# A change to a kernel

A Trainium2 kernel in raw Bass. Each change is traced through the code before it is run; then its result is given, and at the end why.

## The inputs

The reference program's inputs, by name, type and shape:

~~~text
x: float32 [8, 512, 256]
ctx_1024: float32 [8, 1601, 256]
L0_attn_past_kv: float32 [16, 16, 16]
L0_attn_W_qkv: float32 [256, 768]
L0_attn_gn_weight: float32 [16]
L0_attn_gn_bias: float32 [16]
L0_xattn_Wq: float32 [256, 256]
L0_xattn_bq: float32 [256]
L0_xattn_Wk: float32 [256, 256]
L0_xattn_bk: float32 [256]
L0_xattn_Wv: float32 [256, 256]
L0_xattn_bv: float32 [256]
L0_xattn_Wo: float32 [256, 256]
L0_xattn_bo: float32 [256]
L0_ffn_gate_w: float32 [8, 256]
L0_ffn_lb_bias: float32 [8]
L0_ffn_expert_gate_w: float32 [8, 128, 256]
L0_ffn_expert_up_w: float32 [8, 128, 256]
L0_ffn_expert_down_w: float32 [8, 256, 128]
L0_ffn_shared_gate_w: float32 [256, 256]
L0_ffn_shared_up_w: float32 [256, 256]
L0_ffn_shared_down_w: float32 [256, 256]
~~~

## The kernel

This version passes the check below. Parts that the changes do not touch are left out, as marked.

~~~python
from contextlib import ExitStack
import numpy as np
import concourse.bass as bass
from concourse import mybir
F32 = mybir.dt.float32
BF16 = mybir.dt.bfloat16
F32R = mybir.dt.float32r
ALU = mybir.AluOpType
ACT = mybir.ActivationFunctionType
AX = mybir.AxisListType
P = 128
B, T, D, H = 8, 512, 256, 16
HD = D // H
TT = T // P
KT = D // P
HT = P // HD
NT = B * TT
S = 1601
SC = -(-S // P)
# ... lines 20 to 23 left out
SPLIT_PASSES = ((1, 0), (0, 1), (0, 0))
# ... lines 25 to 34 left out
def retention(nc, x_all, ln2, io, cross_inputs):
    with ExitStack() as ctx:
        def sb(name, shape, dt=F32):
            return ctx.enter_context(nc.sbuf_tensor(name, shape, dt))
        def sem(name):
            return ctx.enter_context(nc.semaphore(name))
        ps = ctx.enter_context(nc.psum_tensor("r_ps", [P, 8, 512], F32))
        ident = sb("r_ident", [P, P])
# ... lines 43 to 56 left out
        xnT = [sb(f"r_xnT{part}", [P, KT, T], F32R) for part in ("_rounded", "_rest")]
# ... lines 58 to 81 left out
        x_loaded, consts = sem("x_loaded"), sem("r_consts")
        filled, drained_v, drained_a = sem("r_filled"), sem("r_drained_v"), sem("r_drained_a")
        rounded, chunk_stats = sem("r_rounded"), sem("r_chunk_stats")
# ... lines 85 to 94 left out
        def wait_drained(engine, b, upto):
# ... lines 96 to 99 left out
            if by_act:
                engine.wait_ge(drained_a, b * R_ACT + n)
            else:
                engine.wait_ge(drained_v, b * R_VEC + (KT + n))
        block = ctx.enter_context(nc.Block())
        @block.sync
        def _(sp):
            sp.dma_start(x_all[:, 0:TT, :], io["x"][0].rearrange("(n p) d -> p n d", p=P)).then_inc(x_loaded, 16)
            sp.dma_start(ident[:], io["ident"]).then_inc(ident_loaded, 16)
            sp.dma_start(wqkv[:], io["wqkv"].rearrange("(k p) n -> p k n", p=P)).then_inc(rw_loaded, 16)
            for t, name in ((kscale, "kscale"), (qdecay, "qdecay"), (headmask, "headmask"),
                            (blockmask, "blockmask"), (chunkdecay, "chunkdecay"), (meanw, "meanw"),
                            (decay, "decay"), (past, "past"), (gw, "gw"), (gb, "gb")):
                sp.dma_start(t[:], io[name]).then_inc(consts, 16)
            for b in range(1, B):
                sp.wait_ge(x_loaded, 16 * b)
                sp.dma_start(x_all[:, b * TT:(b + 1) * TT, :],
                             io["x"][b].rearrange("(n p) d -> p n d", p=P)).then_inc(x_loaded, 16)
            cross_inputs.load(sp, io)
        @block.tensor
        def _(pe):
# ... lines 121 to 142 left out
            def product(out_, lhs, rhs):
                for n, (l, r) in enumerate(SPLIT_PASSES):
                    for kk in range(KT):
                        m = pe.matmul(out_, lhs(l, kk), rhs(r, kk), start=n == 0 and kk == 0,
                                      stop=n == len(SPLIT_PASSES) - 1 and kk == KT - 1)
                return m
            def batch(b, last=False):
# ... lines 150 to 157 left out
                for part in range(2):
                    if part and not first:
                        stats(b - 1)
                    for f in range(KT):
                        product(ps[:, bank(), :],
                                lambda l, kk: w_parts[l][:, kk, part * D + f * P:part * D + (f + 1) * P],
                                lambda r, kk: xnT[r][:, kk, :]).then_inc(filled, 1)
                for c in range(TT):
# ... lines 166 to 168 left out
                    if c == 0:
                        pe.wait_ge(drained_a, b * R_ACT + 2 * KT)
# ... lines 171 to 173 left out
                def scores(c):
                    banks = [bank() for _ in range(TT)]
                    for f in range(KT):
                        if c == 0:
                            pe.wait_ge(q_wide, b * KT * HPAIR + (f + 1) * HPAIR)
                        for i, o in enumerate(banks):
                            rows = slice(32 * i, 32 * (i + 1))
# ... lines 181 to 227 left out
            pe.wait_ge(consts, 16 * NCONST)
# ... lines 229 to 236 left out
        def _(act):
# ... lines 238 to 243 left out
            def keep(b, k, dst):
                nc.scalar.activation(dst, read(b, k), ACT.Copy).then_inc(drained_a, 1)
            def widen(b, f):
                act.wait_ge(drained_a, b * R_ACT + (f + 1))
# ... lines 248 to 250 left out
            def round_rows(b, k):
                for f in range(KT):
                    nc.scalar.activation(xnT[0][:, f, :], read(b, k + f), ACT.Copy).then_inc(rounded, 1)
            def keep_out(b, k, c):
                nc.scalar.activation(rT[:, c].rearrange("p f t -> p (f t)"), read(b, k)[:, 0:D],
                                     ACT.Copy).then_inc(drained_a, 1)
# ... lines 257 to 279 left out
            nc.scalar.activation(w_parts[0][:], wqkv[:], ACT.Copy).then_inc(rw_rounded, 1)
            round_rows(0, -KT)
            act.wait_ge(consts, 16 * NCONST)
# ... lines 283 to 289 left out
        def _(pool):
# ... lines 291 to 293 left out
            nc.gpsimd.tensor_tensor(w_parts[1][:], wqkv[:], w_parts[0][:], ALU.subtract).then_inc(rw_split, 1)
            pool.wait_ge(consts, 16 * NCONST)
            def decay_q(b):
                pool.wait_ge(drained_a, b * R_ACT + KT)
# ... lines 298 to 301 left out
            def group_norm(b):
                pool.wait_ge(affine_ready, b + 1)
                nc.gpsimd.tensor_tensor(pool_carrier[:], ga[:], gbm[:], ALU.add)
                for f in range(KT):
                    nc.gpsimd.tensor_scalar(y[:, f, :].rearrange("p (c t) -> p c t", c=TT), rT[:, :, f, :], ga[:, f:f + 1], gbm[:, f:f + 1],
                                            ALU.mult, ALU.add).then_inc(y_ready, 1)
# ... lines 308 to 313 left out
        def _(dve):
# ... lines 315 to 322 left out
            def row_moments(b):
# ... lines 324 to 330 left out
                nc.vector.tensor_scalar(var[:], lmv[:, :, 1], EPS, None, ALU.add).then_inc(var_ready, 1)
# ... lines 332 to 341 left out
            def second_moments(b):
                for half in range(2):
                    dve.wait_ge(y_filled, b * 2 + (half + 1))
                    xb = x_all[:, bass.ds(b * TT + 2 * half, 2), :]
                    nc.vector.tensor_tensor(xb, xb, ps[:, Y_BANKS[half], :].rearrange("p (t d) -> p t d", t=2),
                                            ALU.add).then_inc(x1_ready, 1)
# ... lines 348 to 355 left out
            def batch_moments(chunks):
# ... lines 357 to 360 left out
                nc.vector.scalar_tensor_tensor(out=rs2[:, 1:2], in0=rmv[:, 0:1], scalar=rmv[:, 0:1],
                                               in1=rmv[:, 1:2], op0=ALU.mult, op1=ALU.add).then_inc(stats_ready, 1)
            def batch_variance(b):
# ... lines 364 to 367 left out
                nc.vector.tensor_copy(var[:], rmv[:, 1:2].broadcast_to([P, TT])).then_inc(var_ready, 1)
            def batch_affine(n):
# ... lines 370 to 373 left out
                nc.vector.tensor_tensor(gbm[:], gb[:], gbm[:], ALU.subtract).then_inc(affine_ready, 1)
            def keep_xnT(rows, f, o):
                dve.wait_ge(rounded, rows * KT + (f + 1))
                nc.vector.tensor_tensor(xnT[1][:, f, :], ps[:, o, :], xnT[0][:, f, :],
                                        ALU.subtract).then_inc(drained_v, 1)
            def batch(b, roots, first=False, last=False):
# ... lines 380 to 390 left out
                for c in range(TT):
                    o = item()
                    nc.vector.tensor_tensor(kd[:, c, :], ps[:, o, 0:D], kscale[:], ALU.mult)
                    nc.vector.tensor_copy(vz[:, c, :, 0:4:3, :], ps[:, o, D:2 * D].rearrange(
                        "p (h x d) -> p h x d", x=2, d=HD)).then_inc(drained_v, 1)
# ... lines 396 to 403 left out
                def states(c):
                    for f in range(KT):
# ... lines 406 to 409 left out
                        else:
                            link(nc.vector.tensor_tensor(stmp[:], ps[:, o, 0:P], blockmask[:], ALU.mult))
                            nc.vector.scalar_tensor_tensor(out=state[:, c + 1, f, :], in0=state[:, c, f, :],
                                                           scalar=chunkdecay[:, f:f + 1], in1=stmp[:],
                                                           op0=ALU.mult, op1=ALU.add).then_inc(drained_v, 1)
                            dve.wait_ge(drained_v, b * R_VEC + (KT + r_drains(False, k[0])))
                def output(c):
                    assert items[k[0]] == "out"
                    k[0] += 1
                    dve.wait_ge(drained_a, b * R_ACT + r_drains(True, k[0], items))
# ... lines 420 to 448 left out
            dve.wait_ge(consts, 16 * NCONST)
# ... lines 450 to 471 left out
G = 4
GH = H // G
# ... lines 474 to 476 left out
XR = NB * HD
MR = 2
ROWS = 64
PAIRS = GH // 2
FULL = S // 512
TAIL_AT = FULL * 512 - 1
TAIL = S - TAIL_AT
W_BANKS = 4
S_BANKS = 3
PIECE = 256
K_COLS = [(i * PIECE, w) for i, w in enumerate(widths(S, PIECE))]
Q_COLS = [(i * PIECE, w) for i, w in enumerate(widths(T, PIECE))]
NQ, NK = len(Q_COLS), len(K_COLS)
SPLITS = KT * NQ + KT * NK
WHOLE = 4
# ... lines 492 to 497 stand in the diff
    for pair in range(PAIRS):
        out += [("max", g, pair, half, t, i) for t in range(TT) for i in range(FULL) for half in range(2)]
        out += [("tails", g, pair, half) for half in range(2)]
    return out
def q_pieces():
    return [("q", f, i) for f in range(KT) for i in range(NQ)]
# ... lines 504 to 510 stand in the diff
        for c, item in zip(chunks, items):
            at[g][c].append(item)
    others = [c for c in range(SC) if c not in (NORM_CHUNK, SHIFT_CHUNK)]
    if prev:
        spread(0, (NORM_CHUNK, 4, 5, 7, 8), [("norm", G - 1), ("oT", 0), ("oT", 1), ("wo", 0), ("wo", 1)])
    for g in range(1, G):
        at[g][NORM_CHUNK].append(("norm", g - 1))
    for g in range(G):
        if g < G - 1 or following:
# ... lines 520 to 529 stand in the diff
    second = [[[] for _ in range(SC)] for _ in range(G)]
    early = 2 * 2 * AHEAD
    for g in range(G):
        if g < G - 1 or following:
            todo = maxima_items((g + 1) % G)
            if prev or g:
                todo = todo[early:]
            for c in range(SC - AHEAD):
                n = 2 * -(-len(todo) // (2 * (SC - AHEAD - c)))
                first[g][c] += todo[0:2]
                second[g][c] += todo[2:n]
                todo = todo[n:]
            assert not todo
        if g < G - 2 or following:
            todo = maxima_items((g + 2) % G)[:early]
            for c in range(SC - AHEAD, SC):
                first[g][c] += todo[0:2]
                second[g][c] += todo[2:4]
                todo = todo[4:]
    pieces = pieces_of(prev, following)
    return [[(first[g][c], pieces[g][c], second[g][c]) for c in range(SC)] for g in range(G)]
# ... lines 551 to 558 stand in the diff
    return out + [("shift", 0)]
def drains(items, by_act):
    return sum((item[0] in BY_ACT) == by_act for item in items)
PLANS = [work_of(b > 0, b < B - 1) for b in range(B)]
PROLOGUE = prologue_items()
END = [("norm", G - 1), ("oT", 0), ("oT", 1), ("wo", 0), ("wo", 1)]
# ... lines 565 to 567 left out
CHUNKS = SC * G
LEADER, TRAILER = -1, B
# ... lines 570 to 574 left out
def done(b, item):
    return NTH[index_of(b, item)]
def split_no(b, kind, f, i):
    if b == 0:
        ahead = {"q": NK + f * NQ, "k": f * (NK + KT * NQ)}
    else:
        ahead = {"q": f * NQ, "k": KT * NQ + f * NK}
    return b * SPLITS + ahead[kind] + i
class Stats:
    def __init__(self, nc, ctx):
        self.bst = ctx.enter_context(nc.sbuf_tensor("f_bst", [P, NT, 6], F32))
        self.mv = ctx.enter_context(nc.sbuf_tensor("f_mv", [P, NT, 2], F32))
        self.rows = (B - 1) * TT
class CrossInputs:
    def __init__(self, nc, ctx):
        def sb(name, shape):
            return ctx.enter_context(nc.sbuf_tensor(name, shape, F32))
# ... lines 592 to 601 stand in the diff
        self.consts, self.ctx_loaded = sem("x_consts"), sem("ctx_loaded")
        self.ones_set, self.zero_set, self.vst_set = sem("ones_set"), sem("zero_set"), sem("vst_set")
# ... lines 604 to 612 stand in the diff
        pool.memset(self.zero[:], 0.0).then_inc(self.zero_set, 1)
        pool.memset(self.ones(), 1.0).then_inc(self.ones_set, 1)
# ... lines 615 to 621 stand in the diff
            return ctx.enter_context(nc.sbuf_tensor(name, shape, dt))
        def sem(name):
# ... lines 624 to 641 stand in the diff
        xn, xnT = o_all, oT
        mx = sb("x_mx", [P, GH, TT, FULL + 1])
        mparts = sb("x_mparts", [P, TT, GH, MR], F32R)
        mrows = sb("x_mrows", [GH * MR, T], F32R)
        rden = sb("x_rden", [P, TT, GH])
        k_dram = nc.dram_tensor("k_parts", [B, KT, 2, P, S], F32, kind="Internal").ap()
        q_dram = nc.dram_tensor("q_parts", [B, KT, 2, P, T], F32, kind="Internal").ap()
        pv_zeroed, identr_ready, ones_loaded = sem("pv_zeroed"), sem("identr_ready"), sem("ones_loaded")
        ones_set, zero_set, vst_set = given.ones_set, given.zero_set, given.vst_set
        filled, drained_v, drained_a = sem("w_filled"), sem("w_drained_v"), sem("w_drained_a")
        s_filled, exp_done, pv_used = sem("s_filled"), sem("exp_done"), sem("pv_used")
        pv_evac = sem("pv_evac")
        xn_ready, m_loaded = sem("x_xn_ready"), sem("m_loaded")
# ... lines 655 to 660 stand in the diff
        MLOADS = 16 * GH
        KQ = 16 * 2 * NB * 2
        def split(engine, ops, dst, n, count, w):
            engine.wait_ge(drained_a, count)
            whole = rest[:, n % WHOLE, 0:w]
            ops.tensor_tensor(dst(0), whole, zero[:].broadcast_to([P, w]), ALU.add).then_inc(split_step, 1)
            engine.wait_ge(split_step, n + 1)
            ops.tensor_tensor(dst(1), whole, dst(0), ALU.subtract).then_inc(split_done, 1)
            engine.wait_ge(split_done, n + 1)
        def split_q(engine, ops, b, f, i, count):
# ... lines 671 to 694 stand in the diff
                    if "k" in which:
                        sp.wait_ge(k_spilled[f], b * 16 + 16)
                    if f == 0 and "q" in which:
                        sp.wait_ge(q_spilled, b * 16 + 16)
                for name, dst, src, parts in (("q", qst[g], q_dram, QPARTS), ("k", kst[g], k_dram, KPARTS)):
                    for half in range(2 if name in which else 0):
                        for n, part in enumerate(parts):
                            at = half * ROWS + n * HD
                            rows = src[b, f, part, lo:lo + GH * HD, :].rearrange("(j h d) c -> h d j c", h=2, d=HD)
                            sp.dma_start(dst[at:at + HD, :, :].bitcast(F32), rows[half]).then_inc(kq_loaded[g], 16)
            def attended(b, g):
                sp.wait_ge(s_filled, GH * (b * CHUNKS + (g + 1) * SC))
            def load_shift(g, count):
                sp.wait_ge(drained_a, count)
                for j in range(GH):
                    at = (j % 2) * ROWS + XR
                    sp.dma_start(qst[g][at:at + MR, j // 2, :].bitcast(F32),
                                 mrows[j * MR:(j + 1) * MR, :].bitcast(F32)).then_inc(m_loaded, 16)
            sp.wait_ge(ones_set, 1)
            for g in range(G):
                for half in range(2):
                    at = half * ROWS + XR
                    sp.dma_start(kst[g][at:at + MR, :, :].bitcast(F32), ones).then_inc(ones_loaded, 16)
            spill_k(0, 0)
            load_group(0, 0, "k")
            spill_q(0)
# ... lines 721 to 735 stand in the diff
                    load_group(b, G - 1)
                for g in range(G):
                    if following and g > 1:
                        attended(b, g - 1)
                        load_group(b + 1, g - 1)
                    if g < G - 1 or following:
                        load_shift((g + 1) % G, done(b, ("shift", (g + 1) % G)))
                    if following and g == 1:
                        spill_q(b + 1)
                        spill_k(b + 1, 0)
                        load_group(b + 1, 0)
                    if following and g == 2:
                        spill_k(b + 1, 1)
# ... lines 749 to 754 stand in the diff
                                 kst[g][rows, pair, TAIL_AT:S], start=True, stop=True)
            def fill(b, n, g=0):
                item = STREAM[n]
                kind = item[0]
                if n >= W_BANKS:
                    pe.wait_ge(drained_a if STREAM[n - W_BANKS][0] in BY_ACT else drained_v, NTH[n - W_BANKS])
                o = ps[:, WORK + n % W_BANKS, :]
                if kind == "xnT":
                    pe.wait_ge(xn_ready, b + 2)
                    for t in range(TT):
                        m = pe.transpose(o[:, t * P:(t + 1) * P], xn[:, t, item[1] * P:(item[1] + 1) * P], ident[:])
                elif kind == "q":
                    _, f, i = item
                    pe.wait_ge(drained_a, done(b, ("xnT", 1)))
                    c, w = Q_COLS[i]
                    for kk in range(KT):
                        m = pe.matmul(o[:, 0:w], wq[:, kk, f * P:(f + 1) * P], xnT[:, kk, c:c + w],
# ... lines 772 to 789 stand in the diff
                        pe.wait_ge(kq_loaded[mg], KQ * (1 if b < 0 else b + 1 + (mg <= g)))
                    rows = slice(half * ROWS, half * ROWS + XR)
                    m = pe.matmul(o, qst[mg][rows, pair, t * P:(t + 1) * P], kst[mg][rows, pair, i * 512:(i + 1) * 512],
                                  start=True, stop=True)
                elif kind == "tails":
                    _, mg, pair, half = item
# ... lines 796 to 802 left out
                elif kind == "shift":
                    pe.wait_ge(drained_v, done(b, ("tails", item[1], PAIRS - 1, 1)))
# ... lines 805 to 808 left out
                elif kind == "norm":
                    pe.wait_ge(pv_evac, b * G + g)
                    for t in range(TT):
                        m = pe.transpose(o[:, t * P:(t + 1) * P], ou[:, t * P:(t + 1) * P], ident[:])
                elif kind == "oT":
                    pe.wait_ge(drained_v, done(b, ("norm", G - 1)))
                    for t in range(TT):
                        m = pe.transpose(o[:, t * P:(t + 1) * P], o_all[:, t, item[1] * P:(item[1] + 1) * P],
                                         ident[:])
                elif kind == "wo":
                    pe.wait_ge(drained_a, done(b, ("oT", 1)))
                    for half in range(2):
                        t = 2 * item[1] + half
                        for kk in range(KT):
                            m = pe.matmul(o[:, half * D:(half + 1) * D], oT[:, kk, t * P:(t + 1) * P], wo[:, kk, :],
                                          start=kk == 0, stop=kk == KT - 1)
                m.then_inc(filled, 1)
            def values(b, g, q):
                if q == 0:
                    if b or g:
# ... lines 829 to 835 stand in the diff
                for j in range(GH):
                    slot = (GH * x + issued(j)) % (2 * GH)
                    m = pe.matmul(ps[32 * j:32 * j + HD + 1, PV, :], vst[g][0:w, q, j, :],
                                  probs[0:w, slot, :], start=q == 0, stop=q == SC - 1)
                m.then_inc(pv_used, 1)
            def issued(j):
                return 2 * (j // 2) + (1 - j % 2)
            def scores(b, g, c, pair):
                w = min(P, S - c * P)
                for h in (1, 0):
                    n = GH * (b * CHUNKS + g * SC + c) + issued(2 * pair + h)
                    if n >= S_BANKS:
                        pe.wait_ge(exp_done, n - S_BANKS + 1)
                    rows = slice(h * ROWS, h * ROWS + XR + MR)
                    pe.matmul(ps[0:w, n % S_BANKS, :], kst[g][rows, pair, c * P:c * P + w],
                              qst[g][rows, pair, :], start=True, stop=True).then_inc(s_filled, 1)
# ... lines 852 to 863 left out
            for b in range(B):
                for g in range(G):
                    pe.wait_ge(m_loaded, MLOADS * (b * G + g + 1))
                    for c in range(SC):
# ... lines 868 to 874 left out
                        elif b or g:
                            values(b - (g == 0), (g - 1) % G, SC - 1)
            values(B - 1, G - 1, SC - 1)
# ... lines 878 to 881 left out
        def _(act):
            def drain(b, n, g=0):
# ... lines 884 to 886 left out
                if kind == "q":
                    _, f, i = item
                    keep_whole(o, bq[:, f:f + 1], split_no(b + 1, "q", f, i), Q_COLS[i][1], n)
                elif kind == "k":
                    _, f, i = item
                    keep_whole(o, bk[:, f:f + 1], split_no(b + 1, "k", f, i), K_COLS[i][1], n)
# ... lines 893 to 902 stand in the diff
                    act.wait_ge(filled, n + 1)
                    nc.scalar.activation(xnT[:, item[1], :], o, ACT.Copy).then_inc(drained_a, 1)
                elif kind == "oT":
                    act.wait_ge(filled, n + 1)
                    nc.scalar.activation(oT[:, item[1], :], o, ACT.Copy).then_inc(drained_a, 1)
                elif kind == "shift":
                    if b >= 0:
                        act.wait_ge(m_loaded, (b * G + g + 1) * MLOADS)
                    act.wait_ge(filled, n + 1)
                    nc.scalar.activation(mrows[:], o[0:GH * MR, :], ACT.Copy).then_inc(drained_a, 1)
            def keep_whole(o, bias, i, w, n):
# ... lines 914 to 924 stand in the diff
            n = len(PROLOGUE)
            for b in range(B):
                for g in range(G):
                    for c in range(SC):
                        w = min(P, S - c * P)
                        for pair in range(2):
                            x = b * CHUNKS + g * SC + c
                            for s in range(GH * x + 2 * pair, GH * x + 2 * pair + 2):
# ... lines 933 to 935 left out
                                nc.scalar.activation(probs[0:w, s % (2 * GH), :], ps[0:w, s % S_BANKS, :],
                                                     ACT.Exp, scale=HD ** -0.5).then_inc(exp_done, 1)
                            if c == 1 and pair == 0 and (b or g):
                                if b and g == 0:
                                    act.wait_ge(drained_v, done(b - 1, ("norm", G - 2)))
                                elif b and g == 1:
                                    act.wait_ge(drained_v, done(b, ("norm", G - 1)))
                                elif g >= 2:
                                    act.wait_ge(drained_v, done(b, ("norm", g - 2)))
                                evacuate(b * G + g)
                            for item in [item for part in PLANS[b][g][c][2 * pair:2 * pair + 2] for item in part]:
# ... lines 947 to 949 left out
            act.wait_ge(drained_v, done(B - 1, ("norm", G - 2)))
            evacuate(B * G)
            for n in range(STARTS[-1], len(STREAM)):
                if STREAM[n][0] in BY_ACT:
                    drain(TRAILER, n)
# ... lines 955 to 967 stand in the diff
                nc.gpsimd.tensor_tensor(xb, xb, bo[:].unsqueeze(1).broadcast_to([P, TT, D]), ALU.add).then_inc(biased, 1)
# ... lines 969 to 979 stand in the diff
                if b:
# ... lines 981 to 993 stand in the diff
        @block.vector
        def _(dve):
            steps = [0]
            def link(ins):
                steps[0] += 1
                ins.then_inc(link_x, 1)
                dve.wait_ge(link_x, steps[0])
            def normalise(b):
                for t in range(TT):
                    row = b * TT + t
                    ins = nc.vector.tensor_scalar(xn[:, t, :], x_all[:, row, :], ln2[:, row, 0:1], ln2[:, row, 1:2],
                                                  ALU.subtract, ALU.mult)
                ins.then_inc(xn_ready, 1)
            def drain(b, n, g=0):
# ... lines 1008 to 1011 left out
                if kind == "max":
                    _, _, pair, half, t, i = item
                    nc.vector.tensor_reduce(out=mx[:, 2 * pair + half, t, i:i + 1], in_=o, axis=AX.X,
                                            op=ALU.max).then_inc(drained_v, 1)
                elif kind == "tails":
                    _, _, pair, half = item
# ... lines 1018 to 1024 left out
                elif kind == "norm":
                    lo = item[1] * GH * HD
                    if item[1] == 0 and b < B - 1:
                        dve.wait_ge(drained_a, done(b, ("xnT", 1)))
# ... lines 1029 to 1034 left out
                elif kind == "wo":
# ... lines 1036 to 1038 left out
                    nc.vector.tensor_tensor(xb, xb, o.rearrange("p (n d) -> p n d", n=2), ALU.add).then_inc(drained_v, 1)
            def shift_of(last, o, b, g):
# ... lines 1041 to 1044 left out
                if b >= 0:
                    dve.wait_ge(drained_a, done(b - 1, ("shift", 0)) if g == 0 else done(b, ("shift", g)))
                link(nc.vector.tensor_copy(mparts[:, :, :, 0], negm))
                nc.vector.tensor_tensor(mparts[:, :, :, 1], negm, mparts[:, :, :, 0],
                                        ALU.subtract).then_inc(drained_v, 1)
            def attended_moments():
                dve.wait_ge(drained_v, done(B - 1, ("wo", 1)))
                for t in range(stats.rows):
                    ins = nc.vector.bn_stats(stats.bst[:, t, :], x_all[:, t, :])
                link(ins)
# ... lines 1055 to 1060 stand in the diff
            dve.wait_ge(zero_set, 1)
            for n, item in enumerate(PROLOGUE):
                if item[0] == "q":
                    split_q(dve, nc.vector, 0, item[1], item[2], NTH[n])
                elif item[0] == "k" and item[1] == 0:
                    split_k(dve, nc.vector, 0, item[1], item[2], NTH[n])
                elif item[0] not in BY_ACT:
                    drain(LEADER, n)
            n = len(PROLOGUE)
            for b in range(B):
                for g in range(G):
                    for c in range(SC):
                        if g == 0 and c == 7 and b < B - 1:
                            dve.wait_ge(drained_a, done(b, ("oT", 1)) if b else done(LEADER, ("xnT", 1)))
                            normalise(b + 1)
                        for item in [item for part in PLANS[b][g][c] for item in part]:
# ... lines 1077 to 1107 left out
def feed_forward(nc, x_all, stats, io, out, rows):
    with ExitStack() as ctx:
        def sb(name, shape, dt=F32):
            return ctx.enter_context(nc.sbuf_tensor(name, shape, dt))
        def sem(name):
            return ctx.enter_context(nc.semaphore(name))
# ... lines 1114 to 1116 left out
        ident = sb("f_ident", [P, P])
# ... lines 1118 to 1133 left out
        shift = sb("f_shift", [P, NT])
        xn = sb("f_xn", [P, NT, D])
        xnT = sb("f_xnT", [P, KT, NT * P])
# ... lines 1137 to 1176 left out
        first_consts, consts, stored, link_f = sem("f_first_consts"), sem("f_consts"), sem("f_stored"), sem("f_link")
# ... lines 1178 to 1203 left out
        def at_least(engine, semaphore, count):
            if count > 0:
                engine.wait_ge(semaphore, count)
# ... lines 1207 to 1210 left out
        def wait_rows(engine, n):
            if n in BY_SCALAR:
                engine.wait_ge(xn_scaled, (BY_SCALAR.index(n) + 1) * TT)
            else:
                engine.wait_ge(xn_ready, by_vector.index(n) + 1)
        block = ctx.enter_context(nc.Block())
        @block.sync
        def _(sp):
            sp.dma_start(ident[:], io["ident"]).then_inc(first_consts, 16)
            sp.dma_start(gate_w[:], io["gate_w"].rearrange("(k p) n -> p k n", p=P)).then_inc(first_consts, 16)
            for t, name in ((lb, "lb"), (ones, "ones"), (upper, "upper"), (tile_at, "tile_at"), (tile_no, "tile_no"),
                            (place_no, "place_no"), (token_no, "token_no"), (token_tile, "token_tile")):
                sp.dma_start(t[:], io[name]).then_inc(consts, 16)
            for t, name in ((wg, "wg"), (wu, "wu")):
                sp.dma_start(t[:], io[name][:, E * P:].rearrange("(k p) n -> p k n", p=P)).then_inc(ws_loaded, 16)
            sp.dma_start(wd[:], io["wd"][E * P:].rearrange("(k p) n -> p k n", p=P)).then_inc(ws_loaded, 16)
            for n, name in enumerate(("wg", "wu")):
                sp.dma_start(egu[:, :, n, :], io[name][:, 0:E * P].rearrange("(k p) n -> p k n", p=P)).then_inc(w_loaded, 16)
            sp.dma_start(ed[:], io["wd"][0:E * P].rearrange("(k p) n -> p k n", p=P)).then_inc(w_loaded, 16)
# ... lines 1230 to 1247 left out
        def _(pe):
# ... lines 1249 to 1286 left out
            def gate_up(n, j):
                number = n * SH + j
                cols = slice(n * T, (n + 1) * T)
# ... lines 1290 to 1338 left out
            def turn_hid(q):
# ... lines 1340 to 1343 left out
                pe.transpose(ps[:, UP, 0:P], e_hid[:, q % 2, :], ident[:]).then_inc(eT_filled, 1)
# ... lines 1345 to 1362 left out
            pe.wait_ge(consts, 16 * NCONST)
# ... lines 1364 to 1374 left out
            at = {}
# ... lines 1376 to 1402 left out
        def _(act):
# ... lines 1404 to 1411 left out
            def keep_logitsT(h):
                act.wait_ge(logitsT_filled, h + 1)
                at_least(act, logits_filled, h)
                nc.scalar.activation(logitsT[:], ps[:, GATE, :], ACT.Copy).then_inc(logitsT_kept, 1)
            def keep_turned(n):
                for f in range(KT):
                    act.wait_ge(turned, n * KT + f + 1)
                    nc.scalar.activation(xnT[:, f, n * T:(n + 1) * T], ps[:, turn_bank(n) + f, :],
                                         ACT.Copy).then_inc(xnT_kept, 1)
# ... lines 1421 to 1428 left out
            def keep_xT(q):
                act.wait_ge(xT_filled, q + 1)
                at_least(act, gu_filled, q - 1)
                nc.scalar.activation(xT[:, q % 2, :], ps[:, MISC + q % 2, 0:D], ACT.Copy).then_inc(xT_kept, 1)
# ... lines 1433 to 1436 left out
            def keep_y(q):
# ... lines 1438 to 1441 left out
                nc.scalar.activation(yt[:, k % Y_SLOTS, i, :], ps[:, DOWN + q % 2, 0:D], ACT.Copy).then_inc(y_kept, 1)
# ... lines 1443 to 1469 left out
        def _(pool):
# ... lines 1471 to 1495 left out
        def _(dve):
# ... lines 1497 to 1508 left out
            def guard(n):
                nc.vector.tensor_scalar(mv[:, ROOTS[n], 1], mv[:, ROOTS[n], 1], EPS, None, ALU.add).then_inc(var_ready, 1)
# ... lines 1511 to 1534 left out
            def add_down(n):
                for half in range(2):
# ... lines 1537 to 1542 left out
                    nc.vector.tensor_tensor(xb, xb, ps[:, DOWN + half, :].rearrange("p (t d) -> p t d", t=2),
                                            ALU.add).then_inc(down_drained, 1)
# ... lines 1545 to 1724 left out
def build(nc, io, out, stage=3):
    with ExitStack() as ctx:
# ... lines 1727 to 1729 left out
        rows = Rows(nc)
# ... lines 1731 to 1737 left out
        else:
            with nc.semaphore("dbg") as dbg, nc.Block() as block:
                @block.sync
                def _(sp):
# ... lines 1742 to 1771 left out
def kernel(**inputs):
# ... lines 1773 to 1775 left out
    def rows(v):
# ... lines 1777 to 1801 left out
    io = {}
    for name in arrays:
        arrays[name] = np.ascontiguousarray(arrays[name])
        io[name] = nc.dram_tensor("in_" + name, arrays[name].shape,
# ... lines 1806 to 1810 left out
~~~

## The check

Each version is built for the chip and then run in the instruction-level simulator with its race detector on. The run must end, and the outputs must be finite and agree with the reference within bounds. A version can fail by a data race, a semaphore race, a deadlock, NaN or inf, wrong values, a read of memory that it has not written, or a refusal by the build. The simulator fills memory that was never written with NaN and refuses most reads of bytes that still belong to an earlier tile.

## Change 1, to the kernel above

~~~diff
--- before.py
+++ after.py
@@ -492,6 +492,9 @@
 AHEAD = 4
 NORM_CHUNK, SHIFT_CHUNK = 2, SC - 3
 NEGM_AT = 320
+V_IN_K = SC - 8
+PLACES = 3
+V_ORDER = list(range(V_IN_K, SC)) + list(range(V_IN_K))
 BY_ACT = ("xnT", "q", "k", "v", "shift", "oT")
 def maxima_items(g):
     out = []
@@ -504,7 +507,7 @@
 def k_pieces(f):
     return [("k", f, i) for i in range(NK)]
 def v_pieces():
-    return [("v", c) for c in range(SC)]
+    return [("v", c) for c in V_ORDER]
 def pieces_of(prev, following):
     at = [[[] for _ in range(SC)] for _ in range(G)]
     def spread(g, chunks, items):
@@ -520,10 +523,10 @@
             at[g][SHIFT_CHUNK].append(("shift", (g + 1) % G))
     if following:
         q, k, v = q_pieces(), [k_pieces(f) for f in range(KT)], v_pieces()
-        spread(0, (6, 9, 11, 12), [v[0], ("xnT", 0), ("xnT", 1), q[0]])
-        spread(1, others, q[1:4] + k[0] + v[1:2])
-        spread(2, others, k[1] + v[2:6])
-        spread(3, others, v[6:13])
+        spread(0, (9, 11, 12), [("xnT", 0), ("xnT", 1), q[0]])
+        spread(1, others, q[1:4] + k[0])
+        spread(2, others, k[1] + v[0:4])
+        spread(3, others, v[4:13])
     return at
 def work_of(prev, following):
     first = [[[] for _ in range(SC)] for _ in range(G)]
@@ -551,8 +554,9 @@
 def order(plan):
     return [item for group in plan for chunk in group for part in chunk for item in part]
 def prologue_items():
-    out = k_pieces(0) + [("xnT", f) for f in range(KT)] + q_pieces() + v_pieces()
-    todo, late = maxima_items(0), k_pieces(1)
+    v = v_pieces()
+    out = k_pieces(0) + [("xnT", f) for f in range(KT)] + q_pieces() + k_pieces(1) + v[:SC - V_IN_K]
+    todo, late = maxima_items(0), v[SC - V_IN_K:]
     while todo:
         out += todo[:6] + late[:1]
         todo, late = todo[6:], late[1:]
@@ -592,10 +596,11 @@
         def sem(name):
             return ctx.enter_context(nc.semaphore(name))
         self.ident = sb("x_ident", [P, P])
-        self.wq, self.wk, self.wv, self.wo = (sb("x_w" + n, [P, KT, D]) for n in "qkvo")
+        self.wq, self.wo = (sb("x_w" + n, [P, KT, D]) for n in "qo")
         self.bq, self.bk = sb("x_bq", [P, KT]), sb("x_bk", [P, KT])
         self.bv, self.bo = sb("x_bv", [P, D]), sb("x_bo", [P, D])
-        self.ctxT = sb("x_ctxT", [P, KT, S])
+        self.kp = sb("x_kp", [P, KT, S])
+        self.rest = sb("x_rest", [P, WHOLE, PIECE])
         self.vst = [sb(f"x_vst{g}", [P, SC, GH, HD + 1]) for g in range(G)]
         self.probs = sb("x_probs", [P, 2 * GH, T])
         self.zero = sb("x_zero", [P, 1])
@@ -604,9 +609,11 @@
     def load(self, sp, io):
         for t, name in ((self.ident, "ident"), (self.bq, "bq"), (self.bk, "bk"), (self.bv, "bv"), (self.bo, "bo")):
             sp.dma_start(t[:], io[name]).then_inc(self.consts, 16)
-        for t, name in ((self.wq, "wq"), (self.wk, "wk"), (self.wv, "wv"), (self.wo, "wo")):
-            sp.dma_start(t[:], io[name].rearrange("(k p) n -> p k n", p=P)).then_inc(self.consts, 16)
+        for t, name in ((self.wq[:], "wq"), (self.whole(0), "wk"), (self.whole(1), "wv"), (self.wo[:], "wo")):
+            sp.dma_start(t, io[name].rearrange("(k p) n -> p k n", p=P)).then_inc(self.consts, 16)
         self.load_ctx(sp, io, 0)
+    def whole(self, n):
+        return self.rest[:, KT * n:KT * (n + 1), :]
     def ones(self):
         return self.probs[0:MR].rearrange("p s t -> p (s t)")[:, 0:PAIRS * S].rearrange("p (j c) -> p j c", j=PAIRS)
     def preset(self, pool):
@@ -615,7 +622,7 @@
         for v in self.vst:
             pool.memset(v[:], 1.0).then_inc(self.vst_set, 1)
     def load_ctx(self, sp, io, b):
-        sp.dma_start(self.ctxT[:], io["ctxT"][b].rearrange("(k p) c -> p k c", p=P)).then_inc(self.ctx_loaded, 16)
+        sp.dma_start(self.kp[:], io["ctxT"][b].rearrange("(k p) c -> p k c", p=P)).then_inc(self.ctx_loaded, 16)
 def cross_attention(nc, x_all, ln2, io, given, stats):
     with ExitStack() as ctx:
         def sb(name, shape, dt=F32):
@@ -624,18 +631,19 @@
             return ctx.enter_context(nc.semaphore(name))
         ps = ctx.enter_context(nc.psum_tensor("x_ps", [P, 8, 512], F32))
         PV, WORK = S_BANKS, S_BANKS + 1
-        ident, ctxT = given.ident, given.ctxT
-        wq, wk, wv, wo = given.wq, given.wk, given.wv, given.wo
+        ident, kp, rest = given.ident, given.kp, given.rest
+        ctx_parts, wk_parts, wv_parts = ([sb(f"x_{name}_{part}", [P, KT, n], F32R) for part in ("rounded", "left")]
+                                         for name, n in (("ctx", S), ("wk", D), ("wv", D)))
+        wq, wo = given.wq, given.wo
         bq, bk, bv, bo = given.bq, given.bk, given.bv, given.bo
         consts, ctx_loaded = given.consts, given.ctx_loaded
         identr = sb("x_identr", [P, P], F32R)
         kst = [sb(f"x_kst{g}", [P, PAIRS, S], F32R) for g in range(G)]
         qst = [sb(f"x_qst{g}", [P, PAIRS, T], F32R) for g in range(G)]
-        v_all = sb("x_v_all", [P, SC, D])
-        kp = sb("x_kp", [P, 2, S], F32R)
         vst, probs, zero, ones = given.vst, given.probs, given.zero, given.ones()
-        qp = sb("x_qp", [P, KT, 2, T], F32R)
-        rest = sb("x_rest", [P, WHOLE, PIECE])
+        qp = sb("x_qp", [P, KT, 2, T])
+        v_in_k = kp[:].rearrange("p j c -> p (j c)")[:, 0:V_IN_K * D].rearrange("p (c d) -> p c d", d=D)
+        v_in_q = qp[:].rearrange("p k j t -> p (k j t)").rearrange("p (c d) -> p c d", d=D)
         ou = sb("x_ou", [P, T])
         o_all = sb("x_o_all", [P, TT, D])
         oT = sb("x_oT", [P, KT, T])
@@ -655,6 +663,8 @@
         split_step, split_done = sem("split_step"), sem("split_done")
         q_spilled, k_spilled = sem("q_spilled"), [sem(f"k_spilled{f}") for f in range(KT)]
         v_ready, biased = sem("v_ready"), sem("biased")
+        w_rounded, w_split = sem("xw_rounded"), sem("xw_split")
+        ctx_rounded, ctx_split = sem("ctx_rounded"), sem("ctx_split")
         kq_loaded = [sem(f"kq_loaded{g}") for g in range(G)]
         link_x = sem("x_link")
         NCONST = 9
@@ -671,24 +681,24 @@
             if b:
                 engine.wait_ge(q_spilled, b * 16)
             c, w = Q_COLS[i]
-            split(engine, ops, lambda j: qp[:, f, j, c:c + w], split_no(b, "q", f, i), count, w)
+            split(engine, ops, lambda j: qp[:, f, j, c:c + w].bitcast(F32R), split_no(b, "q", f, i), count, w)
         def split_k(engine, ops, b, f, i, count):
             c, w = K_COLS[i]
             if f:
                 engine.wait_ge(k_spilled[0], b * 16 + 16)
-            elif b:
-                engine.wait_ge(k_spilled[1], b * 16)
-            split(engine, ops, lambda j: kp[:, j, c:c + w], split_no(b, "k", f, i), count, w)
+            else:
+                engine.wait_ge(ctx_split, (b + 1) * NK)
+            split(engine, ops, lambda j: kp[:, j, c:c + w].bitcast(F32R), split_no(b, "k", f, i), count, w)
         block = ctx.enter_context(nc.Block())
         @block.sync
         def _(sp):
             def spill_q(b):
                 sp.wait_ge(split_done, split_no(b, "q", KT - 1, NQ - 1) + 1)
                 sp.dma_start(q_dram[b].rearrange("k j p t -> p (k j) t"),
-                             qp[:].bitcast(F32).rearrange("p k j t -> p (k j) t")).then_inc(q_spilled, 16)
+                             qp[:].rearrange("p k j t -> p (k j) t")).then_inc(q_spilled, 16)
             def spill_k(b, f):
                 sp.wait_ge(split_done, split_no(b, "k", f, NK - 1) + 1)
-                sp.dma_start(k_dram[b, f].rearrange("j p t -> p j t"), kp[:].bitcast(F32)).then_inc(k_spilled[f], 16)
+                sp.dma_start(k_dram[b, f].rearrange("j p t -> p j t"), kp[:]).then_inc(k_spilled[f], 16)
             def load_group(b, g, which="qk"):
                 f, lo = g // 2, (g % 2) * GH * HD
                 if lo == 0:
@@ -721,15 +731,13 @@
             load_group(0, 0, "q")
             load_group(0, 1)
             spill_k(0, 1)
-            load_shift(0, done(LEADER, ("shift", 0)))
             load_group(0, 2)
             load_group(0, 3)
+            load_shift(0, done(LEADER, ("shift", 0)))
             for b in range(B):
                 following = b < B - 1
                 if following:
-                    sp.wait_ge(drained_a, done(b - 1, ("v", SC - 1)))
-                    if b == 0:
-                        sp.wait_ge(drained_a, done(LEADER, ("k", KT - 1, NK - 1)))
+                    sp.wait_ge(v_ready, (b + 1) * PLACES * G)
                     given.load_ctx(sp, io, b + 1)
                 if b:
                     attended(b - 1, G - 1)
@@ -749,6 +757,13 @@
         @block.tensor
         def _(pe):
             pe.wait_ge(consts, 16 * NCONST)
+            pe.wait_ge(w_split, 2)
+            def product(out_, lhs, rhs):
+                for n, (l, r) in enumerate(SPLIT_PASSES):
+                    for kk in range(KT):
+                        m = pe.matmul(out_, lhs(l, kk), rhs(r, kk), start=n == 0 and kk == 0,
+                                      stop=n == len(SPLIT_PASSES) - 1 and kk == KT - 1)
+                return m
             def tail(o, g, pair, half, t):
                 rows = slice(half * ROWS, half * ROWS + XR)
                 return pe.matmul(o[:, t * TAIL:(t + 1) * TAIL], qst[g][rows, pair, t * P:(t + 1) * P],
@@ -772,18 +787,16 @@
                                       start=kk == 0, stop=kk == KT - 1)
                 elif kind == "k":
                     _, f, i = item
-                    pe.wait_ge(ctx_loaded, (b + 2) * 16)
                     c, w = K_COLS[i]
-                    for kk in range(KT):
-                        m = pe.matmul(o[:, 0:w], wk[:, kk, f * P:(f + 1) * P], ctxT[:, kk, c:c + w],
-                                      start=kk == 0, stop=kk == KT - 1)
+                    pe.wait_ge(ctx_split, (b + 1) * NK + i + 1)
+                    m = product(o[:, 0:w + w % 2], lambda l, kk: wk_parts[l][:, kk, f * P:(f + 1) * P],
+                                lambda r, kk: ctx_parts[r][:, kk, c - w % 2:c + w])
                 elif kind == "v":
                     c = item[1]
                     w = min(P, S - c * P)
-                    pe.wait_ge(ctx_loaded, (b + 2) * 16)
-                    for kk in range(KT):
-                        m = pe.matmul(o[0:w, 0:D], ctxT[:, kk, c * P:c * P + w], wv[:, kk, :],
-                                      start=kk == 0, stop=kk == KT - 1)
+                    pe.wait_ge(ctx_split, (b + 1) * NK + c * P // PIECE + 1)
+                    m = product(o[0:w, 0:D], lambda l, kk: ctx_parts[l][:, kk, c * P:c * P + w],
+                                lambda r, kk: wv_parts[r][:, kk, :])
                 elif kind == "max":
                     _, mg, pair, half, t, i = item
                     if (pair, half, t, i) == (0, 0, 0, 0):
@@ -829,7 +842,7 @@
                         pe.wait_ge(pv_evac, b * G + g)
                     else:
                         pe.wait_ge(pv_zeroed, 1)
-                    pe.wait_ge(v_ready, b * 2 * G + 2 * (g + 1))
+                    pe.wait_ge(v_ready, b * PLACES * G + PLACES * (g + 1))
                 x = b * CHUNKS + g * SC + q
                 pe.wait_ge(exp_done, GH * (x + 1))
                 w = min(P, S - q * P)
@@ -893,10 +906,14 @@
                 elif kind == "v":
                     c = item[1]
                     w = min(P, S - c * P)
-                    if c == 0 and b >= 0:
-                        act.wait_ge(v_ready, (b + 1) * 2 * G)
+                    if c < V_IN_K:
+                        act.wait_ge(k_spilled[KT - 1], (b + 2) * 16)
+                        whole = v_in_k[0:w, c, :]
+                    else:
+                        act.wait_ge(q_spilled, (b + 2) * 16)
+                        whole = v_in_q[0:w, c - V_IN_K, :]
                     act.wait_ge(filled, n + 1)
-                    nc.scalar.activation(v_all[0:w, c, :], o[0:w, 0:D], ACT.Copy).then_inc(drained_a, 1)
+                    nc.scalar.activation(whole, o[0:w, 0:D], ACT.Copy).then_inc(drained_a, 1)
                 elif kind == "xnT":
                     if b > 0:
                         act.wait_ge(drained_v, done(b, ("wo", 1)))
@@ -914,11 +931,18 @@
                 if i >= WHOLE:
                     act.wait_ge(split_done, i - WHOLE + 1)
                 act.wait_ge(filled, n + 1)
-                nc.scalar.activation(rest[:, i % WHOLE, 0:w], o[:, 0:w], ACT.Identity, bias=bias).then_inc(drained_a, 1)
+                nc.scalar.activation(rest[:, i % WHOLE, 0:w], o[:, w % 2:w % 2 + w], ACT.Identity,
+                                     bias=bias).then_inc(drained_a, 1)
             def evacuate(group):
                 act.wait_ge(pv_used, group * SC)
                 nc.scalar.activation(ou[:], ps[:, PV, :], ACT.Copy).then_inc(pv_evac, 1)
             act.wait_ge(consts, 16 * NCONST)
+            for n, parts in enumerate((wk_parts, wv_parts)):
+                nc.scalar.activation(parts[0][:], given.whole(n), ACT.Copy).then_inc(w_rounded, 1)
+            act.wait_ge(ctx_loaded, 16)
+            for c, w in K_COLS:
+                nc.scalar.activation(ctx_parts[0][:, :, c:c + w], kp[:, :, c:c + w], ACT.Copy).then_inc(ctx_rounded, 1)
+            act.wait_ge(w_split, 2)
             for n in range(len(PROLOGUE)):
                 if STREAM[n][0] in BY_ACT:
                     drain(LEADER, n)
@@ -955,13 +979,25 @@
         @block.gpsimd
         def _(pool):
             def place_v(g):
-                for rows, lo, hi in ((P, 0, SC - 1), (S - (SC - 1) * P, SC - 1, SC)):
+                for rows, lo, hi, whole in ((P, 0, V_IN_K, v_in_k), (P, V_IN_K, SC - 1, v_in_q),
+                                            (S - (SC - 1) * P, SC - 1, SC, v_in_q)):
+                    at = lo if whole is v_in_k else lo - V_IN_K
                     cols = slice(g * GH * HD, (g + 1) * GH * HD)
                     nc.gpsimd.tensor_tensor(
                         vst[g][0:rows, lo:hi, :, 0:HD],
-                        v_all[0:rows, lo:hi, cols].rearrange("p c (j d) -> p c j d", d=HD),
+                        whole[0:rows, at:at + hi - lo, cols].rearrange("p c (j d) -> p c j d", d=HD),
                         bv[0:rows, cols].rearrange("p (j d) -> p j d", d=HD).unsqueeze(1).broadcast_to(
                             [rows, hi - lo, GH, HD]), ALU.add).then_inc(v_ready, 1)
+            def split_ctx(b):
+                pool.wait_ge(ctx_loaded, (b + 1) * 16)
+                pool.wait_ge(drained_a, done(b - 2, ("v", V_ORDER[-1])))
+                for i, (c, w) in enumerate(K_COLS):
+                    whole = kp[:, :, c:c + w]
+                    rounded, left = (part[:, :, c:c + w] for part in ctx_parts)
+                    nc.gpsimd.tensor_tensor(rounded, whole, zero[:].unsqueeze(2).broadcast_to([P, KT, w]),
+                                            ALU.add).then_inc(ctx_rounded, 1)
+                    pool.wait_ge(ctx_rounded, b * NK + i + 1)
+                    nc.gpsimd.tensor_tensor(left, whole, rounded, ALU.subtract).then_inc(ctx_split, 1)
             def add_bias(b):
                 pool.wait_ge(xn_ready, b + 1)
                 xb = x_all[:, b * TT:(b + 1) * TT, :]
@@ -969,11 +1005,10 @@
             pool.wait_ge(zero_set, 1)
             pool.wait_ge(vst_set, G)
             pool.wait_ge(consts, 16 * NCONST)
-            pool.wait_ge(drained_a, done(LEADER, ("v", SC - 1)))
-            place_v(0)
             for item in k_pieces(1):
                 split_k(pool, nc.gpsimd, 0, item[1], item[2], done(LEADER, item))
-            for g in range(1, G):
+            pool.wait_ge(drained_a, done(LEADER, ("v", V_ORDER[-1])))
+            for g in range(G):
                 place_v(g)
             add_bias(0)
             for b in range(B):
@@ -981,13 +1016,14 @@
                     pool.wait_ge(pv_used, b * CHUNKS)
                     place_v(G - 1)
                 if b < B - 1:
+                    split_ctx(b + 1)
                     for item in q_pieces() + k_pieces(0) + k_pieces(1):
                         if item[0] == "q":
                             split_q(pool, nc.gpsimd, b + 1, item[1], item[2], done(b, item))
                         else:
                             split_k(pool, nc.gpsimd, b + 1, item[1], item[2], done(b, item))
                     add_bias(b + 1)
-                    pool.wait_ge(drained_a, done(b, ("v", SC - 1)))
+                    pool.wait_ge(drained_a, done(b, ("v", V_ORDER[-1])))
                     for g in range(G - 1):
                         pool.wait_ge(pv_used, b * CHUNKS + SC * (g + 1))
                         place_v(g)
@@ -1055,6 +1091,13 @@
                 for t in range(stats.rows):
                     nc.vector.bn_aggr(stats.mv[:, t, :], stats.bst[:, t, :])
             dve.wait_ge(consts, 16 * NCONST)
+            for n, parts in enumerate((wk_parts, wv_parts)):
+                dve.wait_ge(w_rounded, n + 1)
+                nc.vector.tensor_tensor(parts[1][:], given.whole(n), parts[0][:], ALU.subtract).then_inc(w_split, 1)
+            for i, (c, w) in enumerate(K_COLS):
+                dve.wait_ge(ctx_rounded, i + 1)
+                nc.vector.tensor_tensor(ctx_parts[1][:, :, c:c + w], kp[:, :, c:c + w], ctx_parts[0][:, :, c:c + w],
+                                        ALU.subtract).then_inc(ctx_split, 1)
             normalise(0)
             nc.vector.memset(ps[:, PV, :], 0.0).then_inc(pv_zeroed, 1)
             nc.vector.tensor_copy(identr[:], ident[:]).then_inc(identr_ready, 1)
~~~

### Trace

1. The diff, hunk by hunk.
- Constants: `V_IN_K` = 13 − 8 = 5, `PLACES` = 3, `V_ORDER` = 5..12, then 0..4.
- `v_pieces` follows `V_ORDER`. `pieces_of` moves every v piece to groups 2 and 3.
- Prologue: k0, xnT, q, k1, v5..v12, then maxima mixed with v0..v4.
- `CrossInputs`: `wk`, `wv`, `ctxT` go; `kp` (F32, [P,2,1601]) and `rest` move in; wk and wv load into `rest`, ctx loads into `kp`.
- New F32R `ctx_parts`, `wk_parts`, `wv_parts`; `v_all` goes; `qp` becomes F32; views `v_in_k`, `v_in_q`.
- New semaphores `w_rounded`, `w_split`, `ctx_rounded`, `ctx_split`.
- `split_q` and `split_k` write through `bitcast(F32R)`; `split_k` for f = 0 waits on `ctx_split`; the spills drop their bitcast.
- Sync: `load_shift(0)` later; the ctx load waits on `v_ready`.
- PE: `product` for k and v, width `w + w % 2`; `values` counts with `PLACES`.
- ScalarE: v drains into the views, `keep_whole` offset, rounding preamble.
- GpSimd: three-part `place_v`, `split_ctx`, reordered prologue. VectorE: remainder preamble.

2. Counts. `NK` = 7 (six of 256, one of 65), `NQ` = 2, `SPLITS` = 18. Does the new prologue agree with the unchanged `split_no`? For b = 0, k0 is 0..6, q is 7..10, k1 starts at 1·(7+4) = 11. The prologue order k0, q, k1 gives these numbers. `late` holds 5 items and maxima has 2·(24+2) = 52 items, so 9 trips place all five. Group 1 spreads 10 items, group 2 spreads 11, group 3 spreads 9, over 11 chunks in `others`; `zip` drops nothing.

3. View sizes. `v_in_k` needs 5·256 = 1280 of 3202 floats. `v_in_q` has 2·2·512/256 = 8 slots for chunks 5..12, with `c - V_IN_K` from 0 to 7. The third part of `place_v` has rows = 1601 − 1536 = 65, `at` = 7, and the v12 drain writes `[0:65, 7, :]`. Both are in bounds.

4. Weights in `rest`. `whole(0)` is slots 0:2 and `whole(1)` slots 2:4, each [P,2,256]. Can `keep_whole` overwrite them early? ScalarE runs `act.wait_ge(w_split, 2)` before its first drain; `w_split` follows both VectorE reads, each behind `w_rounded`. All four compute engines wait on `consts` ≥ 144, and 5 + 4 = 9 loads still feed it.

5. Odd piece. c = 1536, w = 65: the matmul reads columns 1535:1601 and writes `o[:, 0:66]`; the drain takes `o[:, 1:66]`, which is columns 1536..1600. The wait on `ctx_split` ≥ (b+1)·7 + 7 covers pieces 5 and 6. For v, chunk 12 needs 1536//256 + 1 = 7 and chunk 5 needs 3. `start` is set on the first of six matmuls only, each item in its own bank.

6. `kp` in batch 0. The ctx load is read by ScalarE after `ctx_loaded` ≥ 16 and by VectorE after `ctx_rounded`. `split_k` for f = 0 runs on VectorE behind `ctx_split` ≥ 7, so all reads are finished before the first overwrite. k1 waits on `k_spilled[0]` ≥ 16. The v0..v4 drains wait on `k_spilled[1]` ≥ (−1+2)·16 = 16, and v5..v12 on `q_spilled` ≥ 16. Both spills read fully rewritten tensors.

7. Can the prologue hang? v5 needs `spill_q(0)`, which needs `split_done` ≥ 11 from VectorE, met before. v0 needs `spill_k(0,1)`, behind GpSimd's k1 splits (`split_done` ≥ 18), which no longer sit behind a v wait. `load_shift(0)` needs the last prologue item and now comes after all of these on Sync. `values(0,0,0)` needs `v_ready` ≥ 3, given after the v4 drain. No cycle.

8. Steady state, removed waits. `split_k` lost `k_spilled[1]` ≥ 16b. The chain is now: spill k1 → v0..v4 drains → `place_v` → `v_ready` ≥ 12b → ctx load → `split_ctx` → `ctx_split` ≥ 7(b+1) → `split_k`. That replaces it. The removed `v_ready` wait on ScalarE is replaced through the spills: v of batch b+1 waits on `q_spilled` ≥ 16(b+2), and that spill follows `split_q`, which GpSimd issues after `split_ctx(b+1)`, itself behind the ctx load that waited for all twelve `place_v` increments. So `qp` is not rewritten while `place_v` reads it.

9. `v_ready` by hand. Prologue: 12. Batch 0 end: groups 0..2 give 21; batch 1 start: group 3 gives 24. Sync at b = 1 waits for 24, which needs `pv_used` ≥ 52, the last values of batch 0, issued in group 0 of batch 1. Does PE need Sync before that? It needs `load_shift(0)` from b = 0, already issued. Maxima of group 3 are first needed in group 1, chunks 9..12, and `load_group(1,3)` comes after the ctx load and `attended`. PE's first k item is in group 1. The q splits wait on GpSimd behind `split_ctx`, which needs only the ctx load and an old drain. `keep_whole` for i = 22 needs `split_done` ≥ 19, reachable. With v placed after all k1 pieces in group 2, v5 needs only `q_spilled`, issued at g = 1; v0 in group 3 needs `spill_k(b+1,1)` at g = 2, after `attended(b,1)`, `load_shift(3)`. The waits close.

10. `ctx_parts` reuse. `split_ctx(b)` waits on `done(b-2, ("v", 4))`; for b = 1 that is `done(LEADER, …)`. v4 is the last item that reads `ctx_parts`, and k items precede it on PE; the Trainium skill ("PSUM — Partial Sum Buffer") states that matmuls complete in program order. The GpSimd read-after-write has `pool.wait_ge(ctx_rounded, b*NK + i + 1)`, 8 for b = 1, i = 0, after ScalarE's 7. The change of incrementing engine is ordered: `ctx_rounded` by the drain wait, `ctx_split` by the k0 drains and splits ahead of v4.

11. Space, bytes a partition, cross phase. Added: `ctx_parts` 25616, weight parts 8192. Removed: `ctxT` 12808, `v_all` 13312, `wk` and `wv` 4096. Net +3592. During retention: `ctxT` becomes `kp` at equal size, −4096 for weights, +4096 for `rest`, net 0. Printed tensors give: `x_all` 32768, `kst` 51232, `qst` 16384, `ctx_parts` 25616, `kp` 12808, `vst` 14144, `probs` 16384, `qp` 8192, parts 8192, `wq`/`wo` 4096, `rest` 4096, `o_all`/`oT` 8192, `ou` 2048, `mrows` 2048, `bv`/`bo` 2048, identities 1024, stats (`NT` = 4096 as printed would not fit, so lines left out must rebind it; at 32 rows 1024), small ones about 800. Total about 211,100 against about 212,992 usable. It fits by under 2 KB; padding and left-out allocations are not visible.

12. Operands. GpSimd touches SBUF only. The new F32R matmul inputs are written under F32R names by engines; moving widths 256 and 66 are even. The odd 65-column F32R stationary operand also occurs in `scores`; the start at column 1535 is 4-byte aligned. On further float32r rules the Trainium skill does not say.

13. Forecast. No traced hazard or cycle stands. The riskiest new access is the v drain into `kp`, closed by `act.wait_ge(k_spilled[KT - 1], (b + 2) * 16)`. The remaining risk is the narrow SBUF margin or a float32r build rule. A pass is the likeliest result.

Verdict before the run: it passes the check (chance of passing: 66 in 100).

### Result

The version failed with a semaphore race.

~~~text
SemaphoreRace: Pool (I-20248) increments semaphore 142:split_step from 11 to 12 and is not ordered after DVE (I-21431)'s wait for it >= 9, which can be met by DVE (I-21429) (incremented it to 9) and also by this update: on hardware the wait may pass after either.
~~~

## Trying a fix

`split_no` numbers the first batch k0 0..6, q 7..10, k1 11..17. DVE splits k0 and q; its wait for `split_step` >= 9 belongs to n = 8. Pool's increment from 11 to 12 is n = 11, the first k1 piece. Before it in the k1 loop Pool waits only for `k_spilled[0]` >= 16, behind `split_done` >= 7, and for the drain, where `keep_whole` needs `split_done` >= 8. Neither covers q splits 8, 9 and 10. The change set this off in `prologue_items` by placing k1 directly after q, and on Pool by moving the v wait behind the k1 loop. A repair can put Pool behind split 10. `split_done` is shared too, so its waits for 11 need the same order. One wait for 11 before the loop covers both semaphores.

~~~diff
--- before.py
+++ after.py
@@ -1006,4 +1006,5 @@
             pool.wait_ge(vst_set, G)
             pool.wait_ge(consts, 16 * NCONST)
+            pool.wait_ge(split_done, split_no(0, "k", KT - 1, 0))
             for item in k_pieces(1):
                 split_k(pool, nc.gpsimd, 0, item[1], item[2], done(LEADER, item))
~~~

The count is 1·(7 + 4) + 0 = 11, and all eleven increments come from DVE, whose last `split_done` follows all its `split_step` increments. Pool's later increments are then ordered after every increment that the DVE, ScalarE and Sync waits up to 11 count. DVE reaches split 10 without any Pool split, so no cycle appears. Later batches split on Pool alone. The remaining risk is a second fault that the early stop hid, in the steady state or left-out lines. Chance of passing: 79 in 100.

The patched version passed the check.

The run confirms that one wait for 11 orders this handover and that no second fault shows in the simulator; the patched version was not run on a chip. The patch cures the fault. It gives up the overlap of the k1 splits with q splits 8 to 10. The cause's "and on Pool by moving the v wait" is false: in the passing kernel that wait, before any `max` item, did not cover split 10. The k1 drain did.

## Why change 1 failed

For a wait for at least a count, an increment that the wait did not count is safe when it is ordered after the wait, or after the increments that the wait counted. The message names an update ordered after neither.

In the passing kernel k1 was `late`, behind six `max` items. The first of them waits on `kq_loaded`, behind `spill_q(0)`, so each k1 drain followed all the q splits.

The result on a chip could be wrong (not run). An early GpSimd increment can release the subtract before `dst(0)` is written, and the Trainium skill ("VectorE: DVE Perf Modes") states that a VectorE read directly after its own write can be stale without a semaphore.

The trace in hindsight. No step mentioned `split_step`. Step 7 named both engines behind `split_done` but asked only whether the prologue can hang. Its "`split_done` ≥ 11 from VectorE" is not assured: GpSimd's split 11 can supply the eleventh increment before the subtract of split 10 ends, so step 6's "Both spills read fully rewritten tensors" is not assured for `qp` either. In the patched version both hold.

Step 2 found the numbers, "k0 is 0..6, q is 7..10, k1 starts at 1·(7+4) = 11", and checked only that they match the new order. Step 6's "k1 waits on `k_spilled[0]` ≥ 16" guards `kp` and does not reach the q splits. Step 10 asked the right question, "The change of incrementing engine is ordered", for the two new semaphores alone. The same question put to the pair in the unchanged `split` would have found the gap behind step 13's "No traced hazard or cycle stands".

Step 11's "`NT` = 4096 as printed" is false: `NT = B * TT` is 8·4 = 32, so nothing needs to rebind it, and its 1024 bytes for the stats stand. The trace named no second fault, and the passing run shows none.

To carry over. When a change reorders work items, list every counting semaphore that two engines increment in turn, including those in unchanged helpers. At each handover, take every wait, on any engine, that counts the first engine's increments. Check that the second engine's first increment, where that wait does not count it, is ordered after that wait, or after all the increments that it counts.
